# A change to a kernel

A Trainium2 kernel in raw Bass. Each change is traced through the code before it is run; then its result is given, and at the end why.

## The inputs

From the reference program:

~~~python
kernel_name = 'mk_vit_tower_d1_tok_img512_r4_c966cf'
~~~

The reference program's inputs, by name, type and shape:

~~~text
x: float32 [64, 3, 224, 224]
L0_tok_W: float32 [128, 2352]
L0_tok_b: float32 [128]
L0_tok_class_token: float32 [1, 128]
L0_tok_pos_embed: float32 [65, 128]
L0_attn_Wq: float32 [128, 128]
L0_attn_bq: float32 [128]
L0_attn_Wk: float32 [128, 128]
L0_attn_bk: float32 [128]
L0_attn_Wv: float32 [128, 128]
L0_attn_bv: float32 [128]
L0_attn_Wo: float32 [128, 128]
L0_attn_bo: float32 [128]
L0_ffn_ln_scale: float32 [128]
L0_ffn_ln_bias: float32 [128]
L0_ffn_shared_in_w: float32 [512, 128]
L0_ffn_shared_out_w: float32 [128, 256]
L0_ffn_shared_out_b: float32 [128]
L0_ffn_expert_in_w: float32 [512, 128]
L0_ffn_expert_out_weight: float32 [8, 128, 256]
L0_ffn_expert_out_bias: float32 [8, 128]
L0_ffn_group_gate_w: float32 [2, 128]
L0_ffn_expert_gate_w: float32 [8, 128]
L0_ffn_group_bias: float32 [2]
L0_ffn_expert_bias: float32 [8]
~~~

## The kernel

This version passes the check below. Parts that the changes do not touch are left out, as marked.

~~~python
from contextlib import ExitStack
import numpy as np
import concourse.bass as bass
from concourse import mybir
F32 = mybir.dt.float32
F32R = mybir.dt.float32r
ALU = mybir.AluOpType
ACT = mybir.ActivationFunctionType
AX = mybir.AxisListType
IMAGES, CHANNELS, SIDE, GRID = 64, 3, 224, 8
PATCH = SIDE // GRID
NPATCH = GRID * GRID
SEQ = NPATCH + 1
D = 128
IN_D = CHANNELS * PATCH * PATCH
NMAIN = IN_D // 128
NTAIL = IN_D - NMAIN * 128
GROUP_IMAGES = 8
GROUPS = IMAGES // GROUP_IMAGES
TOK = GROUP_IMAGES * NPATCH
TILES = TOK // 128
HEADS, DH = 8, 16
HP = HEADS // 2
H = 256
HC = H // 128
EXPERTS, EG = 8, 4
NGATE = 2 + EXPERTS
# ... lines 28 to 31 left out
C_ID, C_PAR, C_TRI, C_THR, C_HROW, C_HMASK, C_PMASK = 0, 128, 130, 146, 150, 158, 286
C_B2, C_HEAD = 302, 304
NCONST = 312
V_POS, V_TOK_B, V_BK, V_BV, V_SCALE, V_BIAS = NCONST, NCONST + 64, NCONST + 65, NCONST + 66, NCONST + 67, NCONST + 68
NCOLS = NCONST + 69
# ... lines 37 to 52 left out
        self.sem = ctx.enter_context(nc.semaphore(name))
        self.per = per
def need(engine, event, g, k=None):
    value = event.per * g + (event.per if k is None else k)
    if isinstance(value, int) and value <= 0:
        return
    engine.wait_ge(event.sem, value)
def vit_tower(nc, A, out):
    ctx = ExitStack()
    with ctx:
# ... lines 63 to 68 left out
        const = sb("const", [128, NCOLS])
# ... lines 70 to 74 left out
        w_gate = sb("w_gate", [128, NGATE])
# ... lines 76 to 81 left out
        wq, wk, wv, wo = (w_attn[:, i, :] for i in range(4))
        ident = const[:, C_ID:C_ID + 128]
        pos_t = const[:, V_POS:V_POS + NPATCH]
        tok_b, bk_col, bv_col, ln_scale, ln_bias = (const[:, v:v + 1] for v in (V_TOK_B, V_BK, V_BV, V_SCALE, V_BIAS))
        x_main = sb("x_main", [128, NMAIN, TOK])
# ... lines 87 to 103 left out
        v_bd = sb("v_bd", [128, IMAGES // 2, HP, 2, 32])
# ... lines 105 to 117 left out
        h2 = [sb(f"h2_{i}", [128, TOK]) for i in range(2)]
# ... lines 119 to 122 left out
        z_nat = sb("z_nat", [128, TOK])
        z_t = sb("z_t", [128, TOK])
        z_hi = sb("z_hi", [128, TOK], F32R)
        z_lo = sb("z_lo", [128, TOK], F32R)
        cls_scores = sb("cls_scores", [128, IMAGES // 2 * HEADS])
# ... lines 128 to 137 left out
        count = sb("count", [128, TILES, EXPERTS + 1])
# ... lines 139 to 142 left out
        count_t = sb("count_t", [EXPERTS + 1, TOK])
        silu = [sb(f"silu{i}", [128, TOK]) for i in range(2)]
# ... lines 145 to 149 left out
        y_out = sb("y_out", [128, TOK])
# ... lines 151 to 166 left out
        cc_col = sb("cc_col", [128, 1])
        v_cls_rows = sb("v_cls_rows", [128, D])
        h_cls_bo = sb("h_cls_bo", [128, D])
        tc_max0 = sb("tc_max0", [128, 4])
        tc_max = sb("tc_max", [128, 4])
        tc_shift = x_main[:, 8, 0:4 * NPATCH].rearrange("p (a m) -> p a m", m=NPATCH)
        tc_exp = x_main[:, 9, 0:4 * NPATCH].rearrange("p (a m) -> p a m", m=NPATCH)
        tc_cc = sb("tc_cc", [128, 4])
        tc_cc_exp = sb("tc_cc_exp", [128, 4])
        tc_sum = sb("tc_sum", [128, 3, 4])
        tc_prob = x_main[:, 10, 0:4 * NPATCH].rearrange("p (a m) -> p a m", m=NPATCH)
        tc_pcc = sb("tc_pcc", [128, 4])
# ... lines 179 to 184 stand in the diff
        B0 = ps("B0", [128, 512])
        B1 = ps("B1", [128, 512])
        O = ps("O", [128, 512])
        C0 = ps("C0", [128, 512])
# ... lines 189 to 193 left out
        stored = ev("stored", 32)
        acc_full, hT_done = ev("acc_full"), ev("hT_done")
# ... lines 196 to 201 left out
        ks_step, cscore_done, qn_done = ev("ks_step", 2), ev("cscore_done"), ev("qn_done")
# ... lines 203 to 207 left out
        pt_full, pt_done, pv_full = ev("pt_full", TILES), ev("pt_done", TILES), ev("pv_full", TILES)
        pcls_done, acls_done = ev("pcls_done", 2), ev("acls_done", 4)
        o1_done, attn_done = ev("o1_done", 4), ev("attn_done", 8)
        ot_full, ot_done, y_full = ev("ot_full"), ev("ot_done"), ev("y_full")
        hbo_done, h2_done = ev("hbo_done"), ev("h2_done")
        bn2_done, mv2_step = ev("bn2_done", TILES), ev("mv2_step", 6)
        var2_done, rstd2_done = ev("var2_done"), ev("rstd2_done")
        z_done, zt_full, zt_done = ev("z_done", TILES), ev("zt_full"), ev("zt_done", 2)
        zlo_done = ev("zlo_done")
        hhi_done, hlo_done = ev("hhi_done", HC), ev("hlo_done", HC)
        whi_done, wlo_done = ev("whi_done", 0), ev("wlo_done", 0)
        g_full, shift_done, rexp_done = ev("g_full"), ev("shift_done"), ev("rexp_done")
        route_step, comb_done, count_done = ev("route_step", 17), ev("comb_done"), ev("count_done")
        cnt_full, cnt_done = ev("cnt_full"), ev("cnt_done")
        ina_full, inb_full = ev("ina_full", 4), ev("inb_full", 4)
        silu_done, hid_done = ev("silu_done", 4), ev("hid_done", 4)
        sh_full, ysh_done = ev("sh_full"), ev("ysh_done")
        e_full, prod_done = ev("e_full", 2 * TILES), ev("prod_done", 2 * TILES)
# ... lines 226 to 230 left out
        tpe, tact, tdve, tpool = ev("tpe", 0), ev("tact", 0), ev("tdve", 0), ev("tpool", 0)
# ... lines 232 to 251 left out
        def has_last(g):
            return not (isinstance(g, int) and g == 0)
        def out_rows(g, b2):
            rows = out.rearrange("(g t b) n d -> g b n t d", t=TILES, b=2)
# ... lines 256 to 263 stand in the diff
        @block.sync
        def _(sp):
            def load_x(g):
                for i, (a, b) in enumerate(PIECES):
                    need(sp, x_used, g - 1, i + 1)
                    src = A["x_main"][bass.ds(g, 1), :, a:b, :].rearrange("g p j t -> (g p) j t")
                    sp.dma_start(x_main[:, a:b, :], src).then_inc(x_in[i].sem, 16)
                need(sp, acc_full, g - 1)
                src = A["x_tail"][bass.ds(g, 1), :, :].rearrange("g p t -> (g p) t")
                sp.dma_start(x_tail[:, :], src).then_inc(x_in[-1].sem, 16)
            def store(g):
                need(sp, yout_done, g)
                for b2 in range(2):
                    sp.dma_start(out_rows(g, b2), y_out[64 * b2:64 * b2 + 64, :].rearrange("n (t d) -> n t d", d=D))\
                        .then_inc(stored.sem, 16)
            load_x(0)
            load_x(1)
            for dst, src in ffn_loads:
                sp.dma_start(dst, src).then_inc(w_ffn.sem, 16)
            load_x(2)
            load_x(3)
            with sp.Fori(4, GROUPS) as g:
                store(g - 4)
                load_x(g)
# ... lines 288 to 294 stand in the diff
            mm = nc.tensor.matmul
            def transposes(dst, tiles, rows=128):
                for t, src in enumerate(tiles):
                    last = nc.tensor.transpose(dst[0:rows, t * 128:(t + 1) * 128], src, ident)
# ... lines 299 to 370 left out
            def prob_v(g, p):
# ... lines 372 to 377 left out
                for hp in range(HP):
                    c = (p % 2) * 256 + hp * 64
                    pair = v_bd[:, bass.ds(g * TILES + p, 1), hp, :, :].rearrange("p a b c -> p (a b c)")
# ... lines 381 to 398 left out
            def z_transpose(g):
                need(pe, z_done, g)
                if has_next(g):
                    need(pe, hnt_done, g + 1)
# ... lines 403 to 421 stand in the diff
                    need(pe, hid_done, g, k - 1)
                need(pe, zlo_done, g)
                for bank, first, full in ((a_bank, c * 128, ina_full), (b_bank, H + c * 128, inb_full)):
                    cols = slice(first, first + 128)
                    mm(bank[:, 0:n], w_in_hi[:, net, cols], z_hi[:, 0:n], start=True, stop=False)
                    mm(bank[:, 0:n], w_in_hi[:, net, cols], z_lo[:, 0:n], start=False, stop=False)
                    mm(bank[:, 0:n], w_in_lo[:, net, cols], z_hi[:, 0:n], start=False, stop=True)\
# ... lines 429 to 440 stand in the diff
                if t == 0:
# ... lines 442 to 448 stand in the diff
                if final:
                    last.then_inc(sh_full.sem, 1)
            def expert(g, u, rows):
                t, half = u // 2, u % 2
                if u == 0:
                    need(pe, hlo_done, g)
                elif u == 1 and not (isinstance(g, int) and g >= GROUPS - 1):
                    need(pe, sub_done, g + 1)
                elif u == 3:
                    need(pe, ysh_done, g)
                elif u >= 4:
                    need(pe, prod_done, g, u - 3)
                if isinstance(g, int) and g == GROUPS:
                    need(pe, prod_done, g - 1)
                dst = expert_bank(u)
                cols = slice(t * 128, t * 128 + rows)
                for c in range(HC):
                    w_hi, w_lo = (w[:, c, half * EG:(half + 1) * EG, :].rearrange("p e d -> p (e d)")
                                  for w in (w_eout_hi, w_eout_lo))
                    h_hi, h_lo = hidden_hi[:, c, cols], hidden_lo[:, c, cols]
                    mm(dst[0:rows, :], h_hi, w_hi, start=(c == 0), stop=False)
# ... lines 470 to 475 stand in the diff
            pe.wait_ge(hcls_step.sem, 4)
            nc.tensor.transpose(B1[:, 0:128], hn_cls[:, :], ident).then_inc(cpe.sem, 1)
# ... lines 478 to 487 left out
            nc.tensor.transpose(C0[:, 128:256], qn_cls[:, :], ident).then_inc(cpe.sem, 1)
# ... lines 489 to 492 left out
            def body(g, par):
                nxt, last = has_next(g), has_last(g)
# ... lines 495 to 504 left out
                if last:
                    if isinstance(g, int) and g == 1:
# ... lines 507 to 512 stand in the diff
                    ffn_in(g - 1, 3, TOK)
                fill(0, 1)
# ... lines 515 to 521 left out
                score(g, 2)
                fill(6, 9)
# ... lines 524 to 529 stand in the diff
                if last:
                    counts(g - 1, TILES, 128)
# ... lines 532 to 540 left out
                if last:
                    shared_out(g - 1, 2, 128, False)
                    shared_out(g - 1, 3, 128, True)
                    expert(g - 1, 0, 128)
                attn_transpose(g)
                if nxt:
                    to_natural(g + 1)
# ... lines 548 to 553 stand in the diff
                    expert(g - 1, 3, 128)
                if nxt:
                    normed_t(g + 1)
# ... lines 557 to 562 stand in the diff
                    expert(g - 1, 7, 128)
            pe.wait_ge(cdve.sem, 19)
# ... lines 565 to 608 stand in the diff
        @block.scalar
        def _(act):
            def go(dst, src, func=ACT.Copy, **kw):
                return nc.scalar.activation(dst, src, func, **kw)
            def natural(g, par):
                need(act, nat_full, g)
                need(act, h2_done, g - 2)
                go(h_nat[par][:, :], B0[:, :]).then_inc(nat_done.sem, 1)
            def normed_t(g):
                need(act, hnt_full, g)
                go(hn_t[:, :], B1[:, :]).then_inc(hnt_done.sem, 1)
            def k_plain(g):
                need(act, k_full, g)
                go(k_t[:, :], B1[:, :], ACT.Relu, bias=bk_col[:, 0:1]).then_inc(kt_done.sem, 1)
# ... lines 623 to 649 left out
            def probs_out(g, p):
# ... lines 651 to 653 left out
                go(probs_t[p % 2][:, :], prob_bank(p)[:, :]).then_inc(pt_done.sem, 1)
            def attn_out(g):
                need(act, ot_full, g)
                go(attn_t[:, :], B1[:, :]).then_inc(ot_done.sem, 1)
            def z_out(g, n):
                need(act, zt_full, g)
                need(act, inb_full, g - 1)
                for dst in (z_hi, z_t):
                    go(dst[:, 0:n], B1[:, 0:n], ACT.Identity, scale=ln_scale[:, 0:1], bias=ln_bias[:, 0:1])\
# ... lines 663 to 682 stand in the diff
                    for dst, src in first_loads:
                        act.dma_start(dst, src).then_inc(w_first.sem, 16)
                elif i == 2:
                    for dst, src in row_loads:
                        act.dma_start(dst, src).then_inc(w_row.sem, 16)
            act.wait_ge(cpe.sem, 1)
            go(hn_cls_t[:, :], B1[:, 0:128]).then_inc(cact.sem, 1)
            act.wait_ge(cpe.sem, 3)
            go(k_cls_t[:, :], C0[:, 0:1]).then_inc(cact.sem, 1)
            go(qn_cls_t[:, :], C0[:, 128:129]).then_inc(cact.sem, 1)
# ... lines 693 to 700 left out
            def body(g, par):
                nxt, last = has_next(g), has_last(g)
# ... lines 703 to 711 left out
                    silus(g - 1, 3, TOK)
                exps(g, 0)
# ... lines 714 to 719 stand in the diff
                    route_exp(g - 1, TILES, 128)
                else:
                    act.wait_ge(w_ffn.sem, FFN)
                    for i in range(2):
                        go(w_in_hi[:, i], w_in_raw[i][:, :]).then_inc(whi_done.sem, 1)
# ... lines 725 to 730 stand in the diff
                probs_out(g, 3)
                attn_out(g)
# ... lines 733 to 738 stand in the diff
                        go(w_eout_hi[:, c].rearrange("p e d -> p (e d)"), w_eout_raw[c].rearrange("p a b -> p (a b)"))\
# ... lines 740 to 759 stand in the diff
            hidden_high(GROUPS, 0, IMAGES)
            hidden_high(GROUPS, 1, IMAGES)
            counts_out(GROUPS, IMAGES)
        @block.vector
        def _(dve):
            v = nc.vector
            def bcast(ap, n):
                return ap.unsqueeze(len(ap.shape)).to_broadcast(list(ap.shape) + [n])
            def moments(src, stats, m, var, scale, offset, bn_done, step, var_done, g, tiles, rows):
                r, T = slice(0, rows), slice(0, tiles)
                for t in range(tiles):
                    v.bn_stats(stats[r, t, :], src[r, t * 128:(t + 1) * 128]).then_inc(bn_done.sem, 1)
                need(dve, bn_done, g, tiles)
                v.tensor_tensor(m[r, 1, T], stats[r, T, 1], stats[r, T, 4], ALU.add).then_inc(step.sem, 1)
                v.tensor_tensor(m[r, 2, T], stats[r, T, 1], stats[r, T, 4], ALU.subtract).then_inc(step.sem, 1)
# ... lines 775 to 851 left out
            def attn_sum(g, half):
# ... lines 853 to 857 left out
                dst = attn_nat[:, 2 * half:2 * half + 2].rearrange("p a h e d -> p (a h) e d")
# ... lines 859 to 863 left out
            def residual(g, par):
                need(dve, y_full, g)
                need(dve, hbo_done, g)
                v.tensor_tensor(h2[par][:, :], B0[:, :], h_nat[par][:, :], ALU.add).then_inc(h2_done.sem, 1)
            def norm2(g, src, tiles, rows):
                need(dve, h2_done, g)
                moments(src, stats2, mv2, var2, 1.0 + LN_EPS, LN_EPS * LN_EPS, bn2_done, mv2_step, var2_done, g, tiles,
                        rows)
                need(dve, rstd2_done, g)
# ... lines 873 to 879 stand in the diff
                v.tensor_tensor(e_logit[r, 0:S].rearrange("p (t a) e -> p t (a e)", a=2), gates_ps[:, :, 2:NGATE],
                                gb[:, :, 2:NGATE], ALU.add).then_inc(route_step.sem, 1)
            def choose(g, tiles, rows):
                def chained(ins):
                    nonlocal n
                    ins.then_inc(route_step.sem, 1)
                    n += 1
                    need(dve, route_step, g, n)
                n = 2
                r, T, S = slice(0, rows), tiles, 2 * tiles
                need(dve, route_step, g, n)
                chained(v.tensor_tensor(g_sel[r, 0:T, 1], g_logit[r, 0:T, 1], g_logit[r, 0:T, 0], ALU.is_gt))
                chained(v.tensor_scalar(g_sel[r, 0:T, 0], g_sel[r, 0:T, 1], -1.0, 1.0, ALU.mult, ALU.add))
                chained(v.tensor_reduce(e_max[r, 0:S], e_logit[r, 0:S], AX.X, ALU.max))
                need(dve, rexp_done, g - 1)
                v.tensor_tensor(e_shift[r, 0:S], e_logit[r, 0:S], bcast(e_max[r, 0:S], EG), ALU.subtract)\
                    .then_inc(shift_done.sem, 1)
                lj = e_logit[r, 0:S].unsqueeze(2).to_broadcast([rows, S, EG, EG])
                ge = e_ge[r, 0:S].rearrange("p s (i j) -> p s i j", j=EG)
                chained(v.tensor_tensor(ge, lj, bcast(e_logit[r, 0:S], EG), ALU.is_ge))
                chained(v.tensor_tensor(e_ge[r, 0:S], e_ge[r, 0:S],
                                        const[r, C_TRI:C_TRI + 16].unsqueeze(1).to_broadcast([rows, S, 16]), ALU.mult))
                chained(v.tensor_reduce(e_row[r, 0:S], ge, AX.X, ALU.add))
                chained(v.tensor_reduce(e_col[r, 0:S], ge.rearrange("p s i j -> p s j i"), AX.X, ALU.add))
                chained(v.tensor_tensor(e_top[r, 0:S], e_row[r, 0:S], e_col[r, 0:S], ALU.subtract))
                chained(v.tensor_tensor(e_row[r, 0:S], e_top[r, 0:S],
                                        const[r, C_THR:C_THR + EG].unsqueeze(1).to_broadcast([rows, S, EG]), ALU.is_lt))
                cnt = count[r, 0:T, 0:EXPERTS].rearrange("p t (a e) -> p t a e", e=EG)
                need(dve, cnt_full, g - 1)
                v.tensor_tensor(cnt, e_row[r, 0:S].rearrange("p (t a) e -> p t a e", a=2), bcast(g_sel[r, 0:T], EG),
                                ALU.mult).then_inc(count_done.sem, 1)
            def weights(g, tiles, rows):
# ... lines 912 to 917 left out
                r, T, S = slice(0, rows), tiles, 2 * tiles
# ... lines 919 to 932 left out
                assert n == route_step.per, n
            def hidden_mul(g, k, n):
                net, c = k // 2, k % 2
# ... lines 936 to 948 stand in the diff
                if u == 0:
                    need(dve, comb_done, g)
                if half == 0:
                    if t >= 2:
                        need(dve, tree_done, g, t - 1)
                    else:
                        need(dve, tree_done, g - 1, t + 3)
                src = expert_bank(u)
                v.tensor_tensor(prod[t % 2][0:rows, half, :].rearrange("p (e d) -> p e d", d=D),
                                src[0:rows, :].rearrange("p (e d) -> p e d", d=D),
                                bcast(comb[0:rows, t, half * EG:(half + 1) * EG], D), ALU.mult).then_inc(prod_done.sem, 1)
# ... lines 960 to 966 stand in the diff
            v.tensor_tensor(h_cls[:, :], cls_row[:, :], pos0_row[:, :], ALU.mult).then_inc(hcls_step.sem, 1)
            v.tensor_copy(k_sel[:, 0:HEADS], const[:, C_HEAD:C_HEAD + HEADS]).then_inc(cdve.sem, 1)
# ... lines 969 to 977 left out
            v.tensor_tensor(q_cls_raw[:, :], O[:, 0:128], bq_row[:, :], ALU.add).then_inc(cdve.sem, 1)
            v.tensor_tensor(k_cls_raw[:, :], O[:, 128:256], bk_row[:, :], ALU.add).then_inc(cdve.sem, 1)
# ... lines 980 to 1000 left out
            v.tensor_tensor(cc_mul[:, :], qn_cls[:, :], k_cls[:, :], ALU.mult).then_inc(cdve.sem, 1)
            v.tensor_tensor(v_cls_rows[:, :], v_cls[:, :], const[:, C_HMASK:C_HMASK + 128], ALU.mult)\
                .then_inc(cdve.sem, 1)
            v.tensor_tensor(h_cls_bo[:, :], h_cls[:, :], bo2[:, :], ALU.add).then_inc(cdve.sem, 1)
# ... lines 1005 to 1008 left out
            v.tensor_tensor(cc_pick[:, :], cc_row[:, :], const[:, C_HROW:C_HROW + 8], ALU.mult).then_inc(cdve.sem, 1)
            dve.wait_ge(cdve.sem, 18)
            dve.wait_ge(cact.sem, 3)
            v.tensor_scalar(k_sel[:, HEADS:16], const[:, C_HEAD:C_HEAD + HEADS], qn_cls_t[:, 0:1], None, ALU.mult)\
                .then_inc(cdve.sem, 1)
# ... lines 1014 to 1019 stand in the diff
                    logits(g - 1, TILES, 128)
                q_add(g)
                q_norm(g)
                if last and has_last(g - 1):
                    output(g - 2, TILES, 128)
                if last:
                    hidden_mul(g - 1, 0, TOK)
# ... lines 1027 to 1032 stand in the diff
                if last:
# ... lines 1034 to 1039 stand in the diff
                    weights(g - 1, TILES, 128)
# ... lines 1041 to 1050 stand in the diff
                if nxt:
                    norm1(g + 1, 1 - par)
# ... lines 1053 to 1057 left out
                norm2(g, h2[par], TILES, 128)
                if last:
                    for u in range(3, 2 * TILES):
# ... lines 1061 to 1124 stand in the diff
        @block.gpsimd
        def _(pool):
# ... lines 1127 to 1130 left out
            def norm_scale2(g, tiles, rows):
                need(pool, var2_done, g)
                q.tensor_tensor(rstd2[0:rows, 0:tiles], var2[0:rows, 0:tiles], neg_half[0:rows, 0:tiles], ALU.pow)\
                    .then_inc(rstd2_done.sem, 1)
            def bias_residual(g, par):
                need(pool, nat_done, g)
                need(pool, hn_done, g)
                q.tensor_tensor(h_nat[par][:, :].rearrange("p (t d) -> p t d", d=D),
                                h_nat[par][:, :].rearrange("p (t d) -> p t d", d=D),
                                bo2[:, :].unsqueeze(1).to_broadcast([128, TILES, D]), ALU.add).then_inc(hbo_done.sem, 1)
            def class_value(g, half):
                need(pool, rec_done, g, half + 1)
                need(pool, attn_done, g - 1, 4 * half + 4)
                pair = slice(2 * half, 2 * half + 2)
                q.tensor_tensor(p_cls[half][:, :, :, :], exp_cls[:, pair],
                                row_rec[:, pair], ALU.mult).then_inc(pcls_done.sem, 1)
                need(pool, pcls_done, g, half + 1)
                for a in range(2):
                    q.tensor_tensor(attn_cls[half][:, a],
# ... lines 1150 to 1155 stand in the diff
                    q.tensor_tensor(w_in_lo[:, i], w_in_raw[i][:, :], w_in_hi[:, i].bitcast(F32), ALU.subtract)\
                        .then_inc(wlo_done.sem, 1)
# ... lines 1158 to 1163 left out
            def z_low(g, n):
                need(pool, zt_done, g)
                need(pool, inb_full, g - 1)
                q.tensor_tensor(z_lo[:, 0:n], z_t[:, 0:n], z_hi[:, 0:n].bitcast(F32), ALU.subtract)\
                    .then_inc(zlo_done.sem, 1)
# ... lines 1169 to 1172 left out
            def expert_sum(g, t, rows):
                need(pool, prod_done, g, 2 * t + 2)
                r, p = slice(0, rows), prod[t % 2]
                q.tensor_tensor(p[r, 0, :], p[r, 0, :], p[r, 1, :], ALU.add).then_inc(tree1_done.sem, 1)
                need(pool, tree1_done, g, t + 1)
                q.tensor_tensor(p[r, 0, 0:2 * D], p[r, 0, 0:2 * D], p[r, 0, 2 * D:4 * D], ALU.add)\
                    .then_inc(tree2_done.sem, 1)
                need(pool, tree2_done, g, t + 1)
                if t == 0:
                    need(pool, yout_done, g - 1)
                q.tensor_tensor(routed[r, t, :], p[r, 0, 0:D], p[r, 0, D:2 * D], ALU.add)\
                    .then_inc(tree_done.sem, 1)
# ... lines 1185 to 1190 left out
            q.tensor_scalar(cls_var[:, :], cls_mv[:, 1:2], LN_EPS, None, ALU.add).then_inc(cpow_step.sem, 1)
# ... lines 1192 to 1195 left out
            def body(g, par):
                nxt, last = has_next(g), has_last(g)
# ... lines 1198 to 1200 left out
                if last:
                    hidden_low(g - 1, 0, TOK)
# ... lines 1203 to 1208 stand in the diff
                    expert_sum(g - 1, 0, 128)
                norm_scale2(g, TILES, 128)
                if last:
                    for t in range(1, TILES):
                        expert_sum(g - 1, t, 128)
                else:
                    weights_low()
# ... lines 1216 to 1237 stand in the diff
           L0_attn_bk, L0_attn_Wv, L0_attn_bv, L0_attn_Wo, L0_attn_bo, L0_ffn_ln_scale, L0_ffn_ln_bias,
           L0_ffn_shared_in_w, L0_ffn_shared_out_w, L0_ffn_shared_out_b, L0_ffn_expert_in_w,
# ... lines 1240 to 1274 left out
    for name, a in layouts.items():
        a = np.ascontiguousarray(a)
        arrays[f"in_{name}"] = a
        A[name] = nc.dram_tensor(f"in_{name}", a.shape, mybir.dt.from_np(a.dtype), kind="ExternalInput").ap()
# ... lines 1279 to 1282 left out
~~~

## The check

Each version is built for the chip and then run in the instruction-level simulator with its race detector on. The run must end, and the outputs must be finite and agree with the reference within bounds. A version can fail by a data race, a semaphore race, a deadlock, NaN or inf, wrong values, a read of memory that it has not written, or a refusal by the build. The simulator fills memory that was never written with NaN and refuses most reads of bytes that still belong to an earlier tile. The race detector takes semaphore waits and drains, with what follows from them, as order. Queue order serves between TensorE's matmuls and transposes, except in the row-tile case below; on another engine it does not order a compute instruction's write after an earlier compute instruction's read, whatever the distance. It also counts as data races, when nothing orders them, two engines on one PSUM bank and 32-partition quadrant, reads included; two matmuls from different row tiles of one tiling mode into one bank and quadrant; and two Pool instructions in which different Q7 cores both read or both write the same 16 partitions, the cores being counted from each operand's start partition. A wait on an engine's compute instruction covers its earlier compute instructions. Most reads of SBUF or PSUM bytes last written under another tensor's name are refused, padding included.

## Change 1, to the kernel above

~~~diff
--- before.py
+++ after.py
@@ -179,6 +179,7 @@
         tc_pcc_bd = sb("tc_pcc_bd", [128, 2, 16, 2])
         tc_prob_t = sb("tc_prob_t", [128, 256])
         tc_pv = x_main[:, 0:IMAGES // 2 * D // TOK, :].rearrange("p j (a d) -> p (j a) d", d=D)
+        y_cls = x_main[:, 12, 0:D]
         tc_attn_t = sb("tc_attn_t", [128, IMAGES])
         acc = ps("acc", [128, 512])
         scores = ps("scores", [128, 2, 512])
@@ -256,8 +257,19 @@
             return rows[bass.ds(g, 1), b2, 1:SEQ, :, :].rearrange("g n t d -> (g n) t d")
         def prob_bank(p):
             return (B0, B1, B0, B0)[p]
-        def ffn_banks(k):
+        def is_class(g):
+            return isinstance(g, int) and g == GROUPS
+        def ffn_banks(g, k):
+            if is_class(g):
+                bank = (O, acc)[k % 2]
+                return bank[:, 0:64], bank[:, 64:128]
             return (C0, C1) if k % 2 == 0 else (scores[:, 0, :], scores[:, 1, :])
+        def gate_bank(g):
+            return B0 if is_class(g) else C0
+        def count_bank(g):
+            return B0[:, 128:256] if is_class(g) else B1
+        def shared_bank(g):
+            return B0[:, 256:384] if is_class(g) else C0
         def expert_bank(u):
             return (C1, scores[:, 0, :], scores[:, 1, :], C0)[u % 4]
         block = ctx.enter_context(nc.Block())
@@ -288,7 +300,7 @@
             for g in range(GROUPS - 4, GROUPS):
                 store(g)
             need(sp, yout_done, GROUPS)
-            sp.dma_start(out[:, 0, :], y_out[0:IMAGES, 0:D]).then_inc(stored.sem, 16)
+            sp.dma_start(out[:, 0, :], y_cls[0:IMAGES, 0:D]).then_inc(stored.sem, 16)
             sp.wait_ge(stored.sem, 32 * GROUPS + 16)
         @block.tensor
         def _(pe):
@@ -403,19 +415,20 @@
                 transposes(B1, [z_nat[:, t * 128:(t + 1) * 128] for t in range(TILES)]).then_inc(zt_full.sem, 1)
             def gates(g, tiles, rows):
                 need(pe, zt_done, g)
-                need(pe, prod_done, g - 1)
+                if not is_class(g):
+                    need(pe, prod_done, g - 1)
                 for t in range(tiles):
-                    last = mm(C0[0:rows, t * NGATE:(t + 1) * NGATE], z_t[:, t * 128:t * 128 + rows], w_gate[:, :],
+                    last = mm(gate_bank(g)[0:rows, t * NGATE:(t + 1) * NGATE], z_t[:, t * 128:t * 128 + rows], w_gate[:, :],
                               start=True, stop=True)
                 last.then_inc(g_full.sem, 1)
             def ffn_in(g, k, n):
                 net, c = k // 2, k % 2
-                a_bank, b_bank = ffn_banks(k)
-                if k == 0:
+                a_bank, b_bank = ffn_banks(g, k)
+                if is_class(g) and k < 2:
+                    pass
+                elif k == 0:
                     need(pe, route_step, g, 2)
                     need(pe, prod_done, g - 1)
-                elif k == 1 and isinstance(g, int) and g == GROUPS:
-                    need(pe, hid_done, g - 1)
                 elif k == 1:
                     need(pe, sub_done, g)
                 else:
@@ -429,12 +442,14 @@
                         .then_inc(full.sem, 1)
             def counts(g, tiles, rows):
                 need(pe, count_done, g)
-                if isinstance(g, int) and g >= GROUPS - 1:
-                    need(pe, zt_done, g)
+                if isinstance(g, int) and g == GROUPS - 1:
+                    need(pe, zt_done, g + 1)
+                elif not is_class(g):
+                    need(pe, pt_done, g + 1, 2)
                 else:
-                    need(pe, pt_done, g + 1, 2)
+                    need(pe, route_step, g, 2)
                 for t in range(tiles):
-                    last = nc.tensor.transpose(B1[0:EXPERTS + 1, t * 128:t * 128 + rows], count[0:rows, t, :],
+                    last = nc.tensor.transpose(count_bank(g)[0:EXPERTS + 1, t * 128:t * 128 + rows], count[0:rows, t, :],
                                                ident[0:rows, 0:rows])
                 last.then_inc(cnt_full.sem, 1)
             def shared_out(g, t, rows, final):
@@ -442,7 +457,7 @@
                     need(pe, hid_done, g)
                     need(pe, cnt_done, g)
                 cols = slice(t * 128, t * 128 + rows)
-                dst = C0[0:rows, t * D:(t + 1) * D]
+                dst = shared_bank(g)[0:rows, t * D:(t + 1) * D]
                 for c in range(HC):
                     mm(dst, hidden[:, c, cols], w_sout[:, c, :], start=(c == 0), stop=False)
                 last = mm(dst, count_t[:, cols], out_bias[:, :], start=False, stop=True)
@@ -470,6 +485,32 @@
                     mm(dst[0:rows, :], h_hi, w_lo, start=False, stop=False)
                     last = mm(dst[0:rows, :], h_lo, w_hi, start=False, stop=(c == HC - 1))
                 last.then_inc(e_full.sem, 1)
+            def class_scores():
+                need(pe, cscore_done, GROUPS - 1)
+                need(pe, hT_done, GROUPS - 1)
+                for half in range(2):
+                    last = nc.tensor.transpose(acc[:, half * 128:(half + 1) * 128],
+                                               cls_scores[:, half * 128:(half + 1) * 128], ident)
+                last.then_inc(tpe.sem, 1)
+            def class_probs():
+                pe.wait_ge(tdve.sem, 11)
+                for half in range(2):
+                    last = nc.tensor.transpose(acc[:, 256 + half * 128:256 + (half + 1) * 128],
+                                               tc_prob[:, 2 * half:2 * half + 2, :].rearrange("p b m -> p (b m)"), ident)
+                last.then_inc(tpe.sem, 1)
+            def class_values():
+                pe.wait_ge(tact.sem, 3)
+                pe.wait_ge(tdve.sem, 13)
+                pe.wait_ge(tpool.sem, 1)
+                mm(acc[:, 0:IMAGES], v_cls_rows[:, :], tc_pcc_bd[:, :, :, :].rearrange("p a b c -> p (a b c)"),
+                   start=True, stop=False, skip_group_check=True)
+                for pair in range(IMAGES // 2):
+                    last = mm(acc[:, 2 * pair:2 * pair + 2], tc_pv[:, pair, :], const[:, C_B2:C_B2 + 2],
+                              start=False, stop=(pair == IMAGES // 2 - 1), skip_group_check=True)
+                last.then_inc(tpe.sem, 1)
+            def class_out():
+                pe.wait_ge(tact.sem, 4)
+                mm(acc[0:IMAGES, 128:256], tc_attn_t[:, :], wo[:, :], start=True, stop=True).then_inc(tpe.sem, 1)
             patch(0, 0, 12)
             pe.wait_ge(w_first.sem, FIRST)
             pe.wait_ge(w_row.sem, ROW)
@@ -507,6 +548,8 @@
                         pe.wait_ge(wlo_done.sem, 4)
                     ffn_in(g - 1, 0, TOK)
                     ffn_in(g - 1, 1, TOK)
+                if not nxt:
+                    class_scores()
                 q_transpose(g)
                 if last:
                     ffn_in(g - 1, 2, TOK)
@@ -524,6 +567,8 @@
                 prob_transpose(g, 1)
                 fill(9, 10)
                 prob_v(g, 1)
+                if not nxt:
+                    class_probs()
                 score(g, 3)
                 fill(10, 13)
                 prob_transpose(g, 2)
@@ -548,6 +593,8 @@
                 if last:
                     expert(g - 1, 1, 128)
                 out_proj(g)
+                if not nxt:
+                    class_values()
                 if last:
                     expert(g - 1, 2, 128)
                 if last:
@@ -557,6 +604,8 @@
                 if last:
                     expert(g - 1, 4, 128)
                     expert(g - 1, 5, 128)
+                if not nxt:
+                    class_out()
                 z_transpose(g)
                 if last:
                     expert(g - 1, 6, 128)
@@ -565,44 +614,26 @@
             groups(pe, body)
             L = GROUPS - 1
             gates(L, TILES, 128)
-            need(pe, cscore_done, L)
-            for half in range(2):
-                last = nc.tensor.transpose(O[:, half * 128:(half + 1) * 128],
-                                           cls_scores[:, half * 128:(half + 1) * 128], ident)
-            last.then_inc(tpe.sem, 1)
-            ffn_in(L, 0, TOK)
-            ffn_in(L, 1, TOK)
-            ffn_in(L, 2, TOK)
-            ffn_in(L, 3, TOK)
-            pe.wait_ge(tdve.sem, 11)
-            for half in range(2):
-                last = nc.tensor.transpose(B0[:, half * 128:(half + 1) * 128],
-                                           tc_prob[:, 2 * half:2 * half + 2, :].rearrange("p b m -> p (b m)"), ident)
-            last.then_inc(tpe.sem, 1)
+            for k in range(4):
+                ffn_in(L, k, TOK)
+            need(pe, z_done, GROUPS, 1)
+            nc.tensor.transpose(B1[:, 0:IMAGES], z_nat[0:IMAGES, 0:128], ident[0:IMAGES, 0:IMAGES])\
+                .then_inc(zt_full.sem, 1)
             counts(L, TILES, 128)
             for t in range(TILES):
                 shared_out(L, t, 128, t == TILES - 1)
-            for u in range(6):
+            gates(GROUPS, 1, IMAGES)
+            for u in range(4):
                 expert(L, u, 128)
-            pe.wait_ge(tdve.sem, 14)
-            pe.wait_ge(tpool.sem, 1)
-            mm(O[:, 0:IMAGES], v_cls_rows[:, :], tc_pcc_bd[:, :, :, :].rearrange("p a b c -> p (a b c)"),
-               start=True, stop=False, skip_group_check=True)
-            for pair in range(IMAGES // 2):
-                last = mm(O[:, 2 * pair:2 * pair + 2], tc_pv[:, pair, :], const[:, C_B2:C_B2 + 2],
-                          start=False, stop=(pair == IMAGES // 2 - 1), skip_group_check=True)
-            last.then_inc(tpe.sem, 1)
+            ffn_in(GROUPS, 0, IMAGES)
+            ffn_in(GROUPS, 1, IMAGES)
+            expert(L, 4, 128)
+            ffn_in(GROUPS, 2, IMAGES)
+            ffn_in(GROUPS, 3, IMAGES)
+            expert(L, 5, 128)
+            counts(GROUPS, 1, IMAGES)
             expert(L, 6, 128)
-            pe.wait_ge(tact.sem, 4)
-            mm(B0[0:IMAGES, 0:D], tc_attn_t[:, :], wo[:, :], start=True, stop=True).then_inc(tpe.sem, 1)
             expert(L, 7, 128)
-            need(pe, z_done, GROUPS, 1)
-            nc.tensor.transpose(B1[:, 0:IMAGES], z_nat[0:IMAGES, 0:128], ident[0:IMAGES, 0:IMAGES])\
-                .then_inc(zt_full.sem, 1)
-            gates(GROUPS, 1, IMAGES)
-            for k in range(4):
-                ffn_in(GROUPS, k, IMAGES)
-            counts(GROUPS, 1, IMAGES)
             shared_out(GROUPS, 0, IMAGES, True)
             expert(GROUPS, 0, IMAGES)
             expert(GROUPS, 1, IMAGES)
@@ -663,20 +694,22 @@
                         .then_inc(zt_done.sem, 1)
             def hidden_high(g, c, n):
                 need(act, hid_done, g, HC + c + 1)
+                if is_class(g):
+                    need(act, e_full, g - 1, 2)
                 go(hidden_hi[:, c, 0:n], silu[c][:, 0:n]).then_inc(hhi_done.sem, 1)
             def route_exp(g, tiles, rows):
                 need(act, shift_done, g)
                 go(e_exp[0:rows, 0:2 * tiles, :], e_shift[0:rows, 0:2 * tiles, :], ACT.Exp).then_inc(rexp_done.sem, 1)
             def silus(g, k, n):
-                need(act, ina_full, g, k + 1)
+                need(act, inb_full if is_class(g) else ina_full, g, k + 1)
                 if k >= 2:
                     need(act, hid_done, g, k - 1)
                 else:
                     need(act, hlo_done, g - 1, k + 1)
-                go(silu[k % 2][:, 0:n], ffn_banks(k)[0][:, 0:n], ACT.Silu).then_inc(silu_done.sem, 1)
+                go(silu[k % 2][:, 0:n], ffn_banks(g, k)[0][:, 0:n], ACT.Silu).then_inc(silu_done.sem, 1)
             def counts_out(g, n):
                 need(act, cnt_full, g)
-                go(count_t[:, 0:n], B1[0:EXPERTS + 1, 0:n]).then_inc(cnt_done.sem, 1)
+                go(count_t[:, 0:n], count_bank(g)[0:EXPERTS + 1, 0:n]).then_inc(cnt_done.sem, 1)
             for i, (a, b) in enumerate(PIECES):
                 act.dma_start(w_patch[:, a:b, :], A["w_patch"][:, a:b, :]).then_inc(w_piece[i].sem, 16)
                 if i == 1:
@@ -714,6 +747,10 @@
                 if last:
                     hidden_high(g - 1, 0, TOK)
                 exps(g, 1)
+                if not nxt:
+                    act.wait_ge(tdve.sem, 4)
+                    go(tc_exp[:, :, :], tc_shift[:, :, :], ACT.Exp).then_inc(tact.sem, 1)
+                    go(tc_cc_exp[:, :], tc_cc[:, :], ACT.Exp).then_inc(tact.sem, 1)
                 probs_out(g, 0)
                 if last:
                     hidden_high(g - 1, 1, TOK)
@@ -725,6 +762,9 @@
                 exps(g, 2)
                 probs_out(g, 1)
                 exps(g, 3)
+                if not nxt:
+                    act.wait_ge(tpe.sem, 2)
+                    go(tc_prob_t[:, :], acc[:, 256:512]).then_inc(tact.sem, 1)
                 probs_out(g, 2)
                 if last:
                     counts_out(g - 1, TOK)
@@ -733,6 +773,9 @@
                 if nxt:
                     natural(g + 1, 1 - par)
                     normed_t(g + 1)
+                else:
+                    act.wait_ge(tpe.sem, 3)
+                    go(tc_attn_t[:, :], acc[:, 0:IMAGES]).then_inc(tact.sem, 1)
                 z_out(g, TOK)
                 if not last:
                     for c in range(HC):
@@ -740,20 +783,13 @@
                             .then_inc(whi_done.sem, 1)
             groups(act, body)
             L = GROUPS - 1
-            route_exp(L, TILES, 128)
-            act.wait_ge(tdve.sem, 4)
-            go(tc_exp[:, :, :], tc_shift[:, :, :], ACT.Exp).then_inc(tact.sem, 1)
-            go(tc_cc_exp[:, :], tc_cc[:, :], ACT.Exp).then_inc(tact.sem, 1)
             for k in range(4):
                 silus(L, k, TOK)
-            act.wait_ge(tpe.sem, 2)
-            go(tc_prob_t[:, :], B0[:, 0:256]).then_inc(tact.sem, 1)
+            z_out(GROUPS, IMAGES)
             hidden_high(L, 0, TOK)
             hidden_high(L, 1, TOK)
+            route_exp(L, TILES, 128)
             counts_out(L, TOK)
-            act.wait_ge(tpe.sem, 3)
-            go(tc_attn_t[:, :], O[:, 0:IMAGES]).then_inc(tact.sem, 1)
-            z_out(GROUPS, IMAGES)
             route_exp(GROUPS, 1, IMAGES)
             for k in range(4):
                 silus(GROUPS, k, IMAGES)
@@ -873,7 +909,7 @@
                 normalise(z_nat, src, mv2, rstd2, z_done, tiles, rows)
             def logits(g, tiles, rows):
                 r, T, S = slice(0, rows), tiles, 2 * tiles
-                gates_ps = C0[r, 0:T * NGATE].rearrange("p (t n) -> p t n", n=NGATE)
+                gates_ps = gate_bank(g)[r, 0:T * NGATE].rearrange("p (t n) -> p t n", n=NGATE)
                 gb = gate_b[r, :].unsqueeze(1).to_broadcast([rows, T, NGATE])
                 need(dve, g_full, g)
                 v.tensor_tensor(g_logit[r, 0:T], gates_ps[:, :, 0:2], gb[:, :, 0:2], ALU.add).then_inc(route_step.sem, 1)
@@ -936,13 +972,15 @@
                 need(dve, silu_done, g, k + 1)
                 need(dve, inb_full, g, k + 1)
                 dst = silu[c] if net else hidden[:, c]
-                v.tensor_tensor(dst[:, 0:n], silu[k % 2][:, 0:n], ffn_banks(k)[1][:, 0:n], ALU.mult)\
+                v.tensor_tensor(dst[:, 0:n], silu[k % 2][:, 0:n], ffn_banks(g, k)[1][:, 0:n], ALU.mult)\
                     .then_inc(hid_done.sem, 1)
             def shared_add(g, src, tiles, rows):
                 need(dve, sh_full, g)
-                need(dve, stored, g - 1)
-                v.tensor_tensor(y_out[0:rows, 0:tiles * D], C0[0:rows, 0:tiles * D], src[0:rows, 0:tiles * D], ALU.add)\
-                    .then_inc(ysh_done.sem, 1)
+                if not is_class(g):
+                    need(dve, stored, g - 1)
+                dst = y_cls if is_class(g) else y_out
+                v.tensor_tensor(dst[0:rows, 0:tiles * D], shared_bank(g)[0:rows, 0:tiles * D],
+                                src[0:rows, 0:tiles * D], ALU.add).then_inc(ysh_done.sem, 1)
             def weigh(g, u, rows):
                 t, half = u // 2, u % 2
                 need(dve, e_full, g, u + 1)
@@ -960,7 +998,8 @@
             def output(g, tiles, rows):
                 need(dve, ysh_done, g)
                 need(dve, tree_done, g, tiles)
-                v.tensor_tensor(y_out[0:rows, 0:tiles * D], y_out[0:rows, 0:tiles * D],
+                y = y_cls if is_class(g) else y_out
+                v.tensor_tensor(y[0:rows, 0:tiles * D], y[0:rows, 0:tiles * D],
                                 routed[0:rows, 0:tiles].rearrange("p t d -> p (t d)"), ALU.add).then_inc(yout_done.sem, 1)
             dve.wait_ge(w_first.sem, FIRST)
             dve.wait_ge(w_row.sem, ROW)
@@ -1014,6 +1053,40 @@
             v.tensor_reduce(cc_col[:, :], cc_pick[:, :], AX.X, ALU.add).then_inc(cdve.sem, 1)
             tokens(0)
             norm1(0, 0)
+            def class_max():
+                dve.wait_ge(tpe.sem, 1)
+                s = acc[:, 0:256].rearrange("p (a m) -> p a m", m=NPATCH)
+                v.tensor_reduce(tc_max0[:, :], s, AX.X, ALU.max).then_inc(tdve.sem, 1)
+                dve.wait_ge(tdve.sem, 1)
+                v.tensor_scalar(tc_max[:, :], tc_max0[:, :], cc_col[:, 0:1], None, ALU.max).then_inc(tdve.sem, 1)
+                dve.wait_ge(tdve.sem, 2)
+                v.tensor_tensor(tc_shift[:, :, :], s, bcast(tc_max[:, :], NPATCH), ALU.subtract)\
+                    .then_inc(tdve.sem, 1)
+                v.tensor_scalar(tc_cc[:, :], tc_max[:, :], -1.0, cc_col[:, 0:1], ALU.mult, ALU.add)\
+                    .then_inc(tdve.sem, 1)
+            def class_softmax():
+                dve.wait_ge(tact.sem, 2)
+                v.tensor_reduce(tc_sum[:, 0, :], tc_exp[:, :, :], AX.X, ALU.add).then_inc(tdve.sem, 1)
+                dve.wait_ge(tdve.sem, 5)
+                v.tensor_tensor(tc_sum[:, 1, :], tc_sum[:, 0, :], tc_cc_exp[:, :], ALU.add).then_inc(tdve.sem, 1)
+                dve.wait_ge(tdve.sem, 6)
+                v.reciprocal(tc_sum[:, 2, :], tc_sum[:, 1, :]).then_inc(tdve.sem, 1)
+                dve.wait_ge(tdve.sem, 7)
+                v.tensor_tensor(tc_pcc[:, :], tc_cc_exp[:, :], tc_sum[:, 2, :], ALU.mult).then_inc(tdve.sem, 1)
+                dve.wait_ge(tdve.sem, 8)
+                for half in range(2):
+                    v.tensor_tensor(tc_pcc_bd[:, half],
+                                    tc_pcc[:, 2 * half:2 * half + 2].unsqueeze(1).to_broadcast([128, 16, 2]),
+                                    bcast(const[:, C_PMASK:C_PMASK + 16], 2), ALU.mult).then_inc(tdve.sem, 1)
+                v.tensor_tensor(tc_prob[:, :, :], tc_exp[:, :, :], bcast(tc_sum[:, 2, :], NPATCH), ALU.mult)\
+                    .then_inc(tdve.sem, 1)
+            def class_weigh(half):
+                dve.wait_ge(tact.sem, 3)
+                pairs = slice(16 * half, 16 * half + 16)
+                v.tensor_tensor(tc_pv[0:64, pairs, :].rearrange("p a (h e d) -> p (a h) e d", e=2, d=DH),
+                                v_bd[0:64, pairs, :, 0, :].rearrange("p a h (e d) -> p (a h) e d", e=2),
+                                bcast(tc_prob_t[0:64, 128 * half:128 * half + 128]
+                                      .rearrange("p (a e) -> p a e", e=2), DH), ALU.mult).then_inc(tdve.sem, 1)
             def body(g, par):
                 nxt, last = has_next(g), has_last(g)
                 if last:
@@ -1027,6 +1100,8 @@
                     hidden_mul(g - 1, 1, TOK)
                     hidden_mul(g - 1, 2, TOK)
                     hidden_mul(g - 1, 3, TOK)
+                if not nxt:
+                    class_max()
                 row_maxes(g, 0)
                 row_maxes(g, 1)
                 row_sums(g, 0)
@@ -1034,6 +1109,8 @@
                     choose(g - 1, TILES, 128)
                 row_maxes(g, 2)
                 row_sums(g, 1)
+                if not nxt:
+                    class_softmax()
                 attn_scale(g, 0)
                 row_maxes(g, 3)
                 if last:
@@ -1041,10 +1118,14 @@
                 row_sums(g, 2)
                 attn_sum(g, 0)
                 row_sums(g, 3)
+                if not nxt:
+                    class_weigh(0)
                 attn_scale(g, 1)
                 attn_sum(g, 1)
                 if nxt:
                     tokens(g + 1)
+                else:
+                    class_weigh(1)
                 if last:
                     shared_add(g - 1, h2[1 - par], TILES, 128)
                     weigh(g - 1, 0, 128)
@@ -1061,64 +1142,34 @@
                         weigh(g - 1, u, 128)
             groups(dve, body)
             L = GROUPS - 1
+            logits(L, TILES, 128)
+            dve.wait_ge(tpe.sem, 4)
+            v.tensor_tensor(h2[0][0:IMAGES, 0:D], acc[0:IMAGES, 128:256], h_cls_bo[0:IMAGES, :], ALU.add)\
+                .then_inc(h2_done.sem, 1)
+            norm2(GROUPS, h2[0], 1, IMAGES)
+            for k in range(4):
+                hidden_mul(L, k, TOK)
+            choose(L, TILES, 128)
             output(L - 1, TILES, 128)
-            logits(L, TILES, 128)
-            choose(L, TILES, 128)
             weights(L, TILES, 128)
-            dve.wait_ge(tpe.sem, 1)
-            s = O[:, 0:256].rearrange("p (a m) -> p a m", m=NPATCH)
-            v.tensor_reduce(tc_max0[:, :], s, AX.X, ALU.max).then_inc(tdve.sem, 1)
-            dve.wait_ge(tdve.sem, 1)
-            v.tensor_scalar(tc_max[:, :], tc_max0[:, :], cc_col[:, 0:1], None, ALU.max).then_inc(tdve.sem, 1)
-            dve.wait_ge(tdve.sem, 2)
-            v.tensor_tensor(tc_shift[:, :, :], s, bcast(tc_max[:, :], NPATCH), ALU.subtract).then_inc(tdve.sem, 1)
-            v.tensor_scalar(tc_cc[:, :], tc_max[:, :], -1.0, cc_col[:, 0:1], ALU.mult, ALU.add).then_inc(tdve.sem, 1)
-            hidden_mul(L, 0, TOK)
-            dve.wait_ge(tact.sem, 2)
-            v.tensor_reduce(tc_sum[:, 0, :], tc_exp[:, :, :], AX.X, ALU.add).then_inc(tdve.sem, 1)
-            dve.wait_ge(tdve.sem, 5)
-            v.tensor_tensor(tc_sum[:, 1, :], tc_sum[:, 0, :], tc_cc_exp[:, :], ALU.add).then_inc(tdve.sem, 1)
-            dve.wait_ge(tdve.sem, 6)
-            v.reciprocal(tc_sum[:, 2, :], tc_sum[:, 1, :]).then_inc(tdve.sem, 1)
-            dve.wait_ge(tdve.sem, 7)
-            v.tensor_tensor(tc_pcc[:, :], tc_cc_exp[:, :], tc_sum[:, 2, :], ALU.mult).then_inc(tdve.sem, 1)
-            dve.wait_ge(tdve.sem, 8)
-            for half in range(2):
-                v.tensor_tensor(tc_pcc_bd[:, half],
-                                tc_pcc[:, 2 * half:2 * half + 2].unsqueeze(1).to_broadcast([128, 16, 2]),
-                                bcast(const[:, C_PMASK:C_PMASK + 16], 2), ALU.mult).then_inc(tdve.sem, 1)
-            v.tensor_tensor(tc_prob[:, :, :], tc_exp[:, :, :], bcast(tc_sum[:, 2, :], NPATCH), ALU.mult)\
-                .then_inc(tdve.sem, 1)
-            hidden_mul(L, 1, TOK)
-            hidden_mul(L, 2, TOK)
-            hidden_mul(L, 3, TOK)
-            dve.wait_ge(tact.sem, 3)
-            v.tensor_tensor(tc_pv[0:64, :, :].rearrange("p a (h d) -> p (a h) d", d=DH)[:, 0:128].rearrange("p (a e) d -> p a e d", e=2),
-                            v_bd[0:64, 0:16, :, 0, :].rearrange("p a h (e d) -> p (a h) e d", e=2),
-                            bcast(tc_prob_t[0:64, 0:128].rearrange("p (a e) -> p a e", e=2), DH), ALU.mult)\
-                .then_inc(tdve.sem, 1)
             shared_add(L, h2[1], TILES, 128)
             weigh(L, 0, 128)
             weigh(L, 1, 128)
-            v.tensor_tensor(tc_pv[0:64, :, :].rearrange("p a (h d) -> p (a h) d", d=DH)[:, 128:256].rearrange("p (a e) d -> p a e d", e=2),
-                            v_bd[0:64, 16:32, :, 0, :].rearrange("p a h (e d) -> p (a h) e d", e=2),
-                            bcast(tc_prob_t[0:64, 128:256].rearrange("p (a e) -> p a e", e=2), DH), ALU.mult)\
-                .then_inc(tdve.sem, 1)
-            v.tensor_copy(tc_sum[:, 0, :], tc_sum[:, 2, :]).then_inc(tdve.sem, 1)
-            for u in range(2, 7):
-                weigh(L, u, 128)
-            dve.wait_ge(tpe.sem, 4)
-            v.tensor_tensor(h2[0][0:IMAGES, 0:D], B0[0:IMAGES, 0:D], h_cls_bo[0:IMAGES, :], ALU.add)\
-                .then_inc(h2_done.sem, 1)
-            norm2(GROUPS, h2[0], 1, IMAGES)
-            weigh(L, 7, 128)
-            output(L, TILES, 128)
             logits(GROUPS, 1, IMAGES)
             choose(GROUPS, 1, IMAGES)
+            weigh(L, 2, 128)
+            weigh(L, 3, 128)
             weights(GROUPS, 1, IMAGES)
-            for k in range(4):
-                hidden_mul(GROUPS, k, IMAGES)
+            hidden_mul(GROUPS, 0, IMAGES)
+            hidden_mul(GROUPS, 1, IMAGES)
+            weigh(L, 4, 128)
+            hidden_mul(GROUPS, 2, IMAGES)
+            hidden_mul(GROUPS, 3, IMAGES)
+            weigh(L, 5, 128)
+            weigh(L, 6, 128)
+            weigh(L, 7, 128)
             shared_add(GROUPS, h2[0], 1, IMAGES)
+            output(L, TILES, 128)
             weigh(GROUPS, 0, IMAGES)
             weigh(GROUPS, 1, IMAGES)
             output(GROUPS, 1, IMAGES)
@@ -1150,6 +1201,14 @@
                                     p_cls[half][:, a].unsqueeze(3).to_broadcast([128, HP, 2, DH]),
                                     v_cls_hp[:, :, :].unsqueeze(2).to_broadcast([128, HP, 2, DH]), ALU.mult)\
                         .then_inc(acls_done.sem, 1)
+            def class_weigh():
+                need(pool, acls_done, GROUPS - 1)
+                pool.wait_ge(tact.sem, 3)
+                q.tensor_tensor(tc_pv[64:128, :, :].rearrange("p a (h e d) -> p (a h) e d", e=2, d=DH),
+                                v_bd[64:128, :, :, 1, :].rearrange("p a h (e d) -> p (a h) e d", e=2),
+                                tc_prob_t[64:128, :].rearrange("p (a e) -> p a e", e=2).unsqueeze(3)
+                                .to_broadcast([64, 128, 2, DH]), ALU.mult).then_inc(tpool.sem, 1)
+                pool.wait_ge(tpool.sem, 1)
             def weights_low():
                 for i in range(2):
                     pool.wait_ge(whi_done.sem, i + 1)
@@ -1203,6 +1262,8 @@
                     hidden_low(g - 1, 1, TOK)
                 class_value(g, 0)
                 class_value(g, 1)
+                if not nxt:
+                    class_weigh()
                 if nxt:
                     norm_scale1(g + 1)
                 if last:
@@ -1216,22 +1277,16 @@
             groups(pool, body)
             L = GROUPS - 1
             z_low(L, TOK)
-            pool.wait_ge(tact.sem, 3)
-            q.tensor_tensor(tc_pv[64:128, :, :].rearrange("p a (h e d) -> p (a h) e d", e=2, d=DH),
-                            v_bd[64:128, :, :, 1, :].rearrange("p a h (e d) -> p (a h) e d", e=2),
-                            tc_prob_t[64:128, :].rearrange("p (a e) -> p a e", e=2).unsqueeze(3)
-                            .to_broadcast([64, 128, 2, DH]), ALU.mult).then_inc(tpool.sem, 1)
-            pool.wait_ge(tpool.sem, 1)
+            norm_scale2(GROUPS, 1, IMAGES)
             hidden_low(L, 0, TOK)
             hidden_low(L, 1, TOK)
+            z_low(GROUPS, IMAGES)
             expert_sum(L, 0, 128)
             expert_sum(L, 1, 128)
-            expert_sum(L, 2, 128)
-            norm_scale2(GROUPS, 1, IMAGES)
-            expert_sum(L, 3, 128)
-            z_low(GROUPS, IMAGES)
             hidden_low(GROUPS, 0, IMAGES)
             hidden_low(GROUPS, 1, IMAGES)
+            expert_sum(L, 2, 128)
+            expert_sum(L, 3, 128)
             expert_sum(GROUPS, 0, IMAGES)
 OUT_SHAPE = (IMAGES, SEQ, D)
 def kernel(x, L0_tok_W, L0_tok_b, L0_tok_class_token, L0_tok_pos_embed, L0_attn_Wq, L0_attn_bq, L0_attn_Wk,
~~~

### Trace

1. Hunks in order.
 - `y_cls` names x_main slot 12, columns 0:128.
 - New helpers send group 8 (class) FFN to O/acc, gates to B0 0:10, counts to B0 128:256, shared output to B0 256:384.
 - sp stores `y_cls`.
 - PE: waits of `gates`, `ffn_in` and `counts` change. Four class functions on bank acc move into body(7). The tail is reordered.
 - ACT: `hidden_high` gains an e_full wait, class `silus` waits on inb_full, and the class exp and copies move into body(7).
 - DVE: class_max, class_softmax and class_weigh move into body(7). The tail is reordered.
 - Pool: class_weigh moves into body(7), and norm_scale2(8) and z_low(8) come earlier.

2. Counts. tdve: class_max gives 1–4, softmax 5, 6, 7, 8, then 9 and 10 (tc_pcc_bd), 11 (tc_prob), weigh 12 and 13. ACT waits 4, PE waits 11 and 13. The old copy that made 14 is gone and the wait is 13. tact: exp 1, cc 2, prob_t 3, attn_t 4. tpe: 1, 2, 3, 4. All agree.

3. Bank acc in body(7). Scores go to 0:256 after `need(pe, hT_done, GROUPS - 1)`. DVE reads after tpe 1. `class_probs` writes 256:512 after tdve 11, which covers that read. ACT reads after tpe 2, and class_values waits tact 3. ACT reads after tpe 3, and class_out waits tact 4. DVE reads after tpe 4. No two engines meet in the bank.
 The accumulation: the start=True matmul sets the bits of columns 0:64 on all quadrants, and the 32 pair matmuls then add, by the Trainium skill's PSUM page. Start=True in class_out clears bits only after 0:64 has been copied.

4. Aliased x_main. The tc_* views take slots 0–10 and y_cls takes 12, of NMAIN = 2352 // 128 = 18. Could patch(7) still be reading? Its matmuls precede class_scores on PE. DVE writes tc_shift after tpe 1, and tc_pv follows tact 3, which comes from tpe 2. Closed. The tc_pv rewrite uses v_bd strides a = 256, h = 64, so (a h) merges. Half 0 takes pairs 0:16 with probability columns 0:128, as before.

5. Is there a cycle in body(7)? DVE class_max precedes row_maxes 0 and waits only for class_scores, which needs cscore_done(7). That event's producer is in left-out lines; nothing printed puts it later.
 class_probs sits after prob_v(1), which needs probs_out(1), hence exps(2), hence row_maxes(2). DVE issues that before class_softmax. Softmax needs tact 2, after exps(1) on ACT. row_maxes(3) waits for score(3), which follows class_probs, but softmax is earlier. ACT's tpe 2 wait is after exps(3), reachable. class_values needs tdve 13, tact 3 and tpool 1, none of which needs later PE work. No cycle shows.

6. Pool class_weigh has operands starting at partition 64, so cores 0–3 handle 64–127. `need(pool, acls_done, GROUPS - 1)` waits for the last preceding Pool instruction, and `pool.wait_ge(tpool.sem, 1)` guards what follows. It reads group 7's v_bd after tact 3, thus after prob_v(7,1). The v_bd writer's own wait is left out.

7. The h2[0] write in the tail: shared_add(6) read h2[0] on DVE, and output(6), with its ysh_done wait, now comes later. Is the write unordered after the read? norm2(7) waits on h2_done(7), raised by a later DVE instruction (residual), and that covers shared_add(6). Closed.
 z_nat for class: the write follows rstd2_done(8), which Pool raises after z_low(7), which waited zt_done(7), after the PE transpose.

8. B1. The class transpose follows gates(7), which waited zt_done(7). counts(7) waits zt_done(8), so ACT has read the class transposes. z_out(8) overwrites z_hi and z_t after inb_full(7). That covers gates(7), ffn_in(7) and, through zlo_done(7), Pool's reads.

9. Progress at the tail's start. DVE: logits(7) needs gates(7), then tpe 4, then norm2(8) needs Pool norm_scale2(8), which follows only z_low(7). hidden_mul(7,0..3) then releases ffn_in(7,2) and (7,3). PE reaches the class transpose with z_done(8,1) already met. ACT runs z_out(8), hidden_high, route_exp(7). DVE choose(7) gives shift_done and count_done, so weights(7) proceeds.

10. B0 for class. gates(8) waits zt_done(8), behind DVE's residual(7) read and ACT's probs_out reads. counts(8) waits `need(pe, route_step, g, 2)`, 17·8+2 = 138, so both logits reads are over. shared_out waits cnt_done(8) before its first matmul. shared_add waits sh_full. Closed.

11. O and acc for the class FFN with k < 2 skipping waits. `need(pe, zlo_done, g)` for 8 chains to z_done(8), behind DVE's attn_scale(7) and the h2[0] read of acc. For k = 2 and 3, hid_done(8,1) and (8,2) free the banks. ACT reads after inb_full and DVE after silu_done, so PE's b matmuls never overlap the reader in one bank.

12. Hidden buffers. With prod_done(7) skipped, the write of hidden_hi columns 0:64 must still follow the reads of experts 0 and 1: `need(act, e_full, g - 1, 2)` is 8·7+2 = 58 and covers exactly those two; experts 2–7 read columns 128 and up. hidden_lo follows hhi_done(8). `hidden` columns are overwritten after DVE waited sh_full(7).

13. comb. weights(8) writes tile 0 while weigh(7,4..7) is pending on tiles 2 and 3: disjoint. weigh(7,0) and (7,1) read tile 0, and choose(8)'s chained route_step waits come after them, which covers those reads. A full prod_done(7) wait inside the omitted lines of weights would deadlock; nothing printed shows one.

14. Tail interleave. PE: experts 0–3, ffn 0 and 1, expert 4, ffn 2 and 3, expert 5, counts, experts 6 and 7. DVE: weigh 0, 1, logits, choose, weigh 2, 3, weights, hidden_mul 0, 1, weigh 4, hidden_mul 2, 3, weigh 5–7. Each DVE item needs only PE work already reachable: ffn_in(8,2) needs hid_done(8,1), before weigh 4. weigh 4 needs tree_done(7,1), and Pool's expert_sum(7,0) follows z_low(8). weigh 6 needs tree_done(7,2), from expert_sum(7,1), before hidden_low(8). hidden_low(8) needs hid_done(8,3) and (8,4), before weigh 6 on DVE. ACT route_exp(8) precedes silus(8).

15. Output. shared_add(8) writes y_cls, so no stored wait is needed. output(7) waits ysh_done(7) and tree_done(7,4), and expert_sum(8,0) waits yout_done(7) for `routed`. The sp total 32·8+16 holds.

16. Weighing: no fault follows from the printed lines. Riskiest is hidden_hi's early overwrite, closed by `need(act, e_full, g - 1, 2)`. Remaining doubt lies in the omitted producer of cscore_done and the omitted waits of weights. The forecast is a pass.

Verdict before the run: it passes the check (chance of passing: 82 in 100).

### Result

The version passed the check.

## Why change 1 passed

A near version failed with a data race:

~~~text
PsumBankConflict: PSUM bank conflict (core 0): Activation READ(O) and the earlier PE WRITE(O) both use PSUM bank 5, partitions 0-31, and nothing orders them: the earlier instruction is PE instruction #1550 and engine Activation is only synchronized with PE instructions through #1530.
Prior Instruction I-2119 :  PE Matmult out=[dt.float32@O_set+320:[[512, 128], [1, 64]]] in=[dt.float32r@z_lo_set:[[512, 128], [1, 64]], dt.float32r@w_in_hi_set+768:[[1024, 128], [1, 128]]] start_tensor_calc=False stop_tensor_calc=False tile_size=(128, 128) tile_position=(0, 0) 
[cut]
~~~

From that version to this one:

~~~diff
--- before.py
+++ after.py
@@ -262,5 +262,6 @@
         def ffn_banks(g, k):
             if is_class(g):
-                return O[:, 128 * k:128 * k + 64], O[:, 128 * k + 64:128 * k + 128]
+                bank = (O, acc)[k % 2]
+                return bank[:, 0:64], bank[:, 64:128]
             return (C0, C1) if k % 2 == 0 else (scores[:, 0, :], scores[:, 1, :])
         def gate_bank(g):
@@ -424,5 +425,5 @@
                 net, c = k // 2, k % 2
                 a_bank, b_bank = ffn_banks(g, k)
-                if is_class(g):
+                if is_class(g) and k < 2:
                     pass
                 elif k == 0:
@@ -446,4 +447,6 @@
                 elif not is_class(g):
                     need(pe, pt_done, g + 1, 2)
+                else:
+                    need(pe, route_step, g, 2)
                 for t in range(tiles):
                     last = nc.tensor.transpose(count_bank(g)[0:EXPERTS + 1, t * 128:t * 128 + rows], count[0:rows, t, :],
@@ -699,5 +702,5 @@
                 go(e_exp[0:rows, 0:2 * tiles, :], e_shift[0:rows, 0:2 * tiles, :], ACT.Exp).then_inc(rexp_done.sem, 1)
             def silus(g, k, n):
-                need(act, ina_full, g, k + 1)
+                need(act, inb_full if is_class(g) else ina_full, g, k + 1)
                 if k >= 2:
                     need(act, hid_done, g, k - 1)
~~~

The easiest place to break is the class FFN. `ffn_banks` puts the a and b halves of each k in one bank, and k and k+2 share that bank. The rule comes from the task's checker and the skill's PSUM page: two engines may not be on one bank and quadrant together, disjoint columns included.

With k and k+1 in different banks, two of the changed lines hold it, together with DVE's wait on silu_done. `need(act, inb_full if is_class(g) else ina_full, g, k + 1)` delays ACT's read until both halves are written. `if is_class(g) and k < 2:` restores `need(pe, hid_done, g, k - 1)` for k = 2 and 3, so PE returns only after DVE has finished the bank's previous pair.

The near version put all four k in O, let class `silus` wait on `ina_full` instead of `inb_full`, and skipped the hid_done waits of the class `ffn_in`. Its message names a PE write at `O_set+320`, which is 128·2+64, with `w_in_hi_set+768`: the b half of k = 2. ACT was synchronized only through #1530. If the near version's PE order matches this one and only matmuls are numbered, the third a matmul of k = 0 is 1548 − 12 − 6 = 1530, so the ACT read is likely the k = 0 silu. The message does not name that read's columns. For that likely pair it is the skipped hid_done wait that leaves it open.

For k < 2 the skipped waits are replaced by `need(pe, zlo_done, g)`, which follows norm2(8) and thus DVE's read of acc. On the chip (not run) the skill predicts a collision error and mostly wrong reads if the two accesses overlap in time.

The trace in hindsight. The forecast was right. Step 11 decided it: it closes the shared bank with inb_full for ACT, silu_done for DVE and hid_done(8,1) and (8,2) for the return to O and acc. The near version lacked the first and the last of these; its DVE wait on silu_done was the same. Step 16 ranked the hidden_hi overwrite as riskiest; step 12's wait value 8·7+2 = 58 recounts correctly, but the near run failed in the bank of step 11. Steps 5, 6 and 13 left open the producer of cscore_done, the writer of v_bd and the omitted waits of weights; the pass settles these for the simulator only.

To carry over. When a change packs matmul outputs that ACT or DVE reads into one PSUM bank and quadrant, check that each reader waits for the last matmul that PE writes there before PE waits for that reader, and that PE waits for the last reader before it writes the bank and quadrant again, even at other columns.
